# A change to a kernel

A Trainium2 kernel in Tile for eight cores. Each change is traced through the code before it is run; then its result is given, and at the end why.

## The inputs

From the reference program:

~~~python
kernel_name = 'mk_pixart_resid_d1_seqx_r2_bda9a6'
~~~

The reference program's inputs, by name, type and shape, before any split over the cores:

~~~text
x: bfloat16 [4, 1024, 512]
cond_1024: bfloat16 [4, 512]
ctx_1024: bfloat16 [4, 1024, 512]
L0_xcond_q_mu: bfloat16 [1, 1, 512]
L0_xcond_q_logsig: bfloat16 [1, 1, 512]
L0_xcond_lnkv_g: bfloat16 [512]
L0_xcond_lnkv_b: bfloat16 [512]
L0_xcond_lnq_g: bfloat16 [512]
L0_xcond_lnq_b: bfloat16 [512]
L0_xcond_lnm_g: bfloat16 [512]
L0_xcond_lnm_b: bfloat16 [512]
L0_xcond_lnp_g: bfloat16 [512]
L0_xcond_lnp_b: bfloat16 [512]
L0_xcond_wk: bfloat16 [512, 512]
L0_xcond_bk: bfloat16 [512]
L0_xcond_wv: bfloat16 [512, 512]
L0_xcond_bv: bfloat16 [512]
L0_xcond_wq: bfloat16 [512, 512]
L0_xcond_bq: bfloat16 [512]
L0_xcond_wu: bfloat16 [512, 512]
L0_xcond_bu: bfloat16 [512]
L0_xcond_w1: bfloat16 [512, 512]
L0_xcond_b1: bfloat16 [512]
L0_xcond_w2: bfloat16 [512, 512]
L0_xcond_b2: bfloat16 [512]
L0_ffn_w_router: bfloat16 [512]
L0_ffn_W_qkv: bfloat16 [1536, 512]
L0_ffn_W_out: bfloat16 [512, 512]
L0_ffn_g1: bfloat16 [512]
L0_ffn_g2: bfloat16 [512]
L0_ffn_W1: bfloat16 [1365, 512]
L0_ffn_W2: bfloat16 [1365, 512]
L0_ffn_W3: bfloat16 [512, 1365]
~~~

## The kernel

This version passes the check below. Parts that the changes do not touch are left out, as marked.

~~~python
import numpy as np
import ml_dtypes
from concourse import mybir, bass
from concourse.libnrt import TRN2_NUM_CORES_PER_NODE, PhysicalAddress, get_dma_mask_from_physical, logical_to_physical_core_id
from concourse.kernels.custom_comms.operand import DstId, remote_transfer
F32 = mybir.dt.float32
BF = mybir.dt.bfloat16
F16 = mybir.dt.float16
U32 = mybir.dt.uint32
A = mybir.AluOpType
AF = mybir.ActivationFunctionType
AX = mybir.AxisListType.X
NODE = TRN2_NUM_CORES_PER_NODE
LN_EPS = 1e-5
RMS_EPS = 1e-6
SC = float(np.float32(512.0 ** 0.5))
E_LOG = float(14 * np.log(2.0))
VS = float(2.0 ** 14)
EPS_A = 1e-8
NEG = -30000.0
def input_shard_spec():
    ab = ("core_a", "core_b")
    full = ("core_a", "core_b", "hbm")
    return {
        "x": (ab, "hbm", None),
        "cond_1024": (ab, None),
        "ctx_1024": (ab, "hbm", None),
        "L0_ffn_W_qkv": (full, None),
        "L0_ffn_W_out": (full, None),
        "L0_ffn_W3": (full, None),
    }
def _tables():
    p = np.arange(128)
    cols = []
    tie = []
# ... lines 36 to 39 left out
        for kb in range(4):
# ... lines 41 to 50 left out
        for kb in range(4):
# ... lines 52 to 55 left out
    return np.stack(cols), np.stack(tie)
def p2p(tc, cc, plan, after=None):
    for arm in tc.SwitchCoreId([mybir.EngineType.Pool], n=NODE):
        lg = arm.logical
        r = lg % 8
        taken = 0
        tr = []
        for src, dst, tgt, n, sem in plan(r):
            pd = logical_to_physical_core_id(lg - r + tgt, arm.node_id_4, trn_type="TRN2")
            free = get_dma_mask_from_physical(arm.pa.phys, pd) & ~taken
            mine = [e for e in range(16) if free >> e & 1][:n]
            assert len(mine) == n
            m = sum(1 << e for e in mine)
            taken |= m
            pa = PhysicalAddress.from_phys(pd)
            tr.append(remote_transfer(dst_ids=[DstId(rid=pa.rid, pnc=pa.pnc)], dma_engine_mask=m,
                                      remote_sem=sem.sem, src=src, dst=dst))
        cc.remote_dma_fused(tr)
        if after is not None and r == 0:
            after()
def kernel(tc, ins, outs):
    nc = tc.nc
    out = outs[0]
    V, S, G, PE = nc.vector, nc.scalar, nc.gpsimd, nc.tensor
    X = {k.replace("L0_xcond_", "").replace("L0_ffn_", "f_"): v for k, v in ins.items()}
# ... lines 81 to 87 left out
    with tc.sbuf_pool(name="const", bufs=1) as cp, \
# ... lines 89 to 97 left out
        def C(shape, dt, name):
            return cp.tile(shape, dt, name=name)
        def CA(shape, dt, name):
            return ap.tile(shape, dt, name=name)
        def CB(shape, dt, name):
            return bp.tile(shape, dt, name=name)
        def pa(name="pa"):
            return psA.tile([128, 512], F32, name=name, tag="pa")
        def row(n):
            return X[n].rearrange("(o d) -> o d", o=1)
        cur = [C]
        def bc(name, src, pool=None, eng=None):
            t = (pool or cur[0])([128, 512], BF, "bc_" + name)
            (eng or nc.sync).dma_start(out=t[:], in_=src.broadcast_to([128, 512]))
            return t
        cb = CA([128, 4, 512], BF, "cb")
        wkT = ap.tile([128, 4, 512], BF, name="wkT", tag="wkT")
        wqT = CA([128, 4, 512], BF, "wqT")
        wvT = CA([128, 4, 512], BF, "wvT")
        wu = CA([128, 4, 512], BF, "wu")
        xb = C([128, 4, 512], BF, "xb")
        idf = C([128, 128], F32, "idf")
        tcl = C([128, 280], F32, "tcl")
        rows = CA([32, 128], BF, "rows")
        w1 = CB([128, 4, 512], BF, "w1")
        w2 = CB([128, 4, 512], BF, "w2")
        sq_ = CB([128, 4, 192], BF, "sq_")
        so_ = CB([128, 4, 64], BF, "so_")
# ... lines 126 to 128 left out
        tlA = wp.tile([85, 2, 512], BF, name="tlA", tag="s2")
# ... lines 130 to 132 left out
        for q in range(2):
            nc.scalar.dma_start(out=cb[:, 2 * q:2 * q + 2, :], in_=ctxv[:, 2 * q:2 * q + 2, :])
        nc.sync.dma_start(out=idf[:], in_=ident[:, :])
        nc.sync.dma_start_transpose(out=wkT[:], in_=X["wk"][:, :])
        names = ["lnkv_g", "lnkv_b", "bk", "bv", "lnq_g", "lnm_b"]
        for i, n in enumerate(names):
            nc.gpsimd.dma_start(out=rows[4 * i:4 * i + 4, :], in_=X[n].rearrange("(c p) -> c p", p=128))
        q_ls = bc("qls", X["q_logsig"].rearrange("a b d -> (a b) d"), CA, nc.scalar)
        q_mu = bc("qmu", X["q_mu"].rearrange("a b d -> (a b) d"), CA, nc.scalar)
        nc.sync.dma_start_transpose(out=wqT[:], in_=X["wq"][:, :])
        nc.sync.dma_start(out=xb[:], in_=X["x"].rearrange("a (k p) d -> p (a k) d", p=128))
        nc.sync.dma_start_transpose(out=wvT[:], in_=X["wv"][:, :])
        nc.sync.dma_start(out=tcl[:], in_=tab[bass.ds(pid, 1), :, :].rearrange("o p c -> p (o c)"))
        nc.sync.dma_start(out=wu[:], in_=X["wu"].rearrange("(c p) j -> p c j", p=128))
        bu_r = bc("bu", row("bu"), CA)
        nc.sync.dma_start(out=w1[:], in_=X["w1"].rearrange("(c p) j -> p c j", p=128))
        nc.sync.dma_start(out=w2[:], in_=X["w2"].rearrange("(c p) j -> p c j", p=128))
        c2r = C([2, 512], BF, "c2r")
        nc.sync.dma_start(out=c2r[0:1, :], in_=row("b2"))
        nc.sync.dma_start(out=c2r[1:2, :], in_=X["cond_1024"][:, :])
        b1row = CA([2, 512], BF, "b1row")
        nc.sync.dma_start(out=b1row[:], in_=row("b1").broadcast_to([2, 512]))
        gm_r = bc("gm", row("lnm_g"))
        lg_r = bc("lnpg", row("lnp_g"))
        lb_r = bc("lnpb", row("lnp_b"))
        nc.sync.dma_start(out=tlA[:, 0, :], in_=X["f_W1"][1280:1365, :])
        nc.sync.dma_start(out=tlA[:, 1, :], in_=X["f_W2"][1280:1365, :])
        nc.sync.dma_start(out=t3in[:], in_=X["f_W3"][:, 1280:1365])
        nc.sync.dma_start(out=mask[:, 0:128], in_=trin[:, :])
        mhalf = C([128, 8], F32, "mhalf")
        V.memset(mhalf[:], -0.5)
# ... lines 164 to 166 left out
        V.memset(ones2[:], 1.0)
        onesf = C([128, 128], F32, "onesf")
        V.memset(onesf[:], 1.0)
        id16 = C([128, 128], F16, "id16")
        V.tensor_copy(id16[:], idf[:])
        idb = C([128, 128], BF, "idb")
        V.tensor_copy(idb[:], idf[:])
        def pt_tile():
            return psT.tile([128, 2, 4, 128], F16, name="PT", tag="PT")
        def rstd(ve, name):
            rs = sp.tile([128, 1], F32, name="rs" + name, tag="rs")
            G.tensor_tensor(rs[:], ve, mhalf[:, 0:1], op=A.pow)
            return rs
        def after(one, first):
            tc.add_manual_dep(one.ins, first.ins.name, mybir.DependencyInfo(mybir.DependencyClass.NoSync, mybir.DependencyReason.DATA), reason="order")
        def bn_pair(srcs, name):
            mv = C([128, 2, 2], F32, "mv" + name)
            for i, src in enumerate(srcs):
                st = sp.tile([128, 6], F32, name="st" + name, tag="st")
                bi = V.bn_stats(st[:], src)
                if name[0] == "x":
                    after(bi, xz_last)
                V.bn_aggr(mv[:, i, :], st[:])
            ve = C([128, 2], F32, "ve" + name)
# ... lines 191 to 194 left out
        def sq_ln(src, ssum, name):
            ss = sp.tile([128, 1], F32, name="ssq" + name, tag="ssq")
            jk = wp.tile([128, 512], BF, name="jk", tag="jk")
            sq = S.activation(jk[:], src, AF.Square, scale=float(512.0 ** -0.5), accum_out=ss[:])
            nm = sp.tile([128, 2], F32, name="nm" + name, tag="nm")
            V.tensor_scalar(nm[:, 0:1], ssum, -1.0 / 512, None, op0=A.mult)
            cc_ = V.tensor_scalar(nm[:, 1:2], nm[:, 0:1], nm[:, 0:1], LN_EPS, op0=A.mult, op1=A.subtract)
            ve = sp.tile([128, 1], F32, name="ve" + name, tag="ve")
            vi = V.tensor_scalar(ve[:], ss[:], nm[:, 1:2], None, op0=A.subtract)
            return nm[:, 0:1], rstd(ve[:], name), (sq, vi)
        def transpose_to(src16, dst_ap, name, eng):
            PT = pt_tile()
            for c in range(4):
                PE.transpose(PT[:, 0, c, :], src16[:, c * 128:(c + 1) * 128], id16[:])
            if eng == "v":
                return V.tensor_copy(dst_ap, PT[:, 0])
            return S.copy(dst_ap, PT[:, 0])
        zT = [CB([128, 4, 256], F16, "zT%d" % g) for g in range(2)]
        slots = [CB([128, 512], F32, "slots%d" % kb) for kb in range(4)]
        def make_z(kb, ssum, eng):
            nm, rs, (sq, vi) = sq_ln(slots[kb][:], ssum, "z")
            z = wp.tile([128, 512], F16, name="z", tag="z")
            zi = V.tensor_scalar(z[:], slots[kb][:], nm, rs[:], op0=A.add, op1=A.mult)
            g, kl = kb // 2, kb % 2
            zc = transpose_to(z, zT[g][:, :, kl * 128:(kl + 1) * 128], "z", eng)
            return sq, vi, zi, zc
        warm = sp.tile([128, 1], F32, name="warm", tag="warm")
        S.activation(warm[:], mhalf[:, 0:1], AF.Exp)
        pcol = psD.tile([128, 32], BF, name="pcol", tag="dn")
# ... lines 224 to 226 left out
        wps = psT.tile([128, 512], F32, name="warmp", tag="PT")
        for _ in range(9):
# ... lines 229 to 235 left out
        cbf = {n: colb[:, 4 * i:4 * i + 4] for i, n in enumerate(names)}
        M16 = CA([128, 4, 512], F16, "M16")
        N16 = ap.tile([128, 4, 512], F16, name="N16", tag="wkT")
        def fold(dst, lT, r):
            for i in range(4):
                p = pa("fold")
                for c in range(4):
                    PE.matmul(p[:], lhsT=lT[:, c, i * 128:(i + 1) * 128], rhs=r[:, c, :], start=c == 0, stop=c == 3)
                S.copy(dst[:, i, :], p[:])
        xinT = CA([128, 4, 512], F16, "xinT")
        def ctx_ln(pr):
            xp = psA.tile([128, 4, 2, 128], F16, name="xp", tag="pa")
            ln = bn_pair([cb[:, 2 * pr + i, :] for i in range(2)], "c%d" % pr)
            for i in range(2):
                nb = 2 * pr + i
                mu, rs = ln[i]
                xz = wp.tile([128, 512], F16, name="xz", tag="z1")
# ... lines 253 to 265 left out
        pbk = psD.tile([128, 8], F32, name="pbk", tag="dn")
# ... lines 267 to 273 left out
        KT = CB([128, 2, 4, 512], F16, "KT")
        Vp = CB([128, 8, 512], F16, "Vp")
        Kh = CA([128, 4, 512], F16, "Kh")
        Vh = CA([128, 4, 512], F16, "Vh")
        def both(cc, src, dst, k):
            p2p(tc, cc, lambda r: [(src, dst(r % 2), r, 8, cc.sems[k]), (src, dst(r % 2), r ^ 1, 8, cc.sems[k])])
        def kproj(cc):
            for j in range(4):
                p = pa("pj")
                for c in range(4):
                    PE.matmul(p[:], lhsT=M16[:, c, j * 128:(j + 1) * 128], rhs=xinT[:, c, :], start=c == 0, stop=c == 3)
                S.activation(Kh[:, j, :], p[:], AF.Identity, scale=col["lnq_g"][:, j:j + 1], bias=bKg[:, j:j + 1])
                if j % 2:
                    js = slice(j - 1, j + 1)
                    both(cc, Kh[:, js, :], lambda h: KT[:, h, js, :], 2 + j // 2)
        els = CA([128, 512], F32, "els")
        S.activation(els[:], q_ls[:], AF.Exp)
        def slot_init(kb):
            mu, rs = xst[kb]
            t = wp.tile([128, 512], F32, name="t", tag="t")
            V.scalar_tensor_tensor(t[:], xb[:, kb, :], mu, els[:], op0=A.subtract, op1=A.mult)
            ssum = sp.tile([128, 1], F32, name="ssum", tag="ssum")
            V.scalar_tensor_tensor(slots[kb][:], t[:], rs, q_mu[:], op0=A.mult, op1=A.add, accum_out=ssum[:])
            make_z(kb, ssum[:], "s")
        xst = bn_pair([xb[:, kb, :] for kb in range(2)], "x0") + bn_pair([xb[:, kb, :] for kb in range(2, 4)], "x1")
        gate = C([128, 1], F32, "gate")
        G.tensor_tensor(gate[:], xst[2][1], xst[3][1], op=A.add)
        SX = [[C([128, 2, 2, 2, 4], F32, "SX%d%d" % (it, q)) for q in range(2)] for it in range(3)]
        scx = C([128, 2, 4], F32, "scx")
        hrcv = C([128, 4, 256], F16, "hrcv")
        rrcv = C([128, 512], F16, "rrcv")
        drcv = C([128, 512], F16, "drcv")
        dum = C([128, 4], F16, "dum")
        V.memset(dum[:], 0.0)
        E = [CB([128, 8, 256], F16, "E%d" % g) for g in range(2)]
        z1T = [CB([128, 4, 256], F16, "z1T%d" % g) for g in range(2)]
        zlT = [CB([128, 4, 256], F16, "zlT%d" % g) for g in range(2)]
        geT = [CB([128, 4, 256], F16, "geT%d" % g) for g in range(2)]
        glT = [CB([128, 4, 256], F16, "glT%d" % g) for g in range(2)]
        b1r = C([2, 512], F16, "b1r")
        onesb = C([2, 128], BF, "onesb")
        V.memset(onesb[:], 1.0)
        t3s = C([85, 64], BF, "t3s")
        def pair(cc, src, dst, n, k):
            p2p(tc, cc, lambda r: [(src, dst, r ^ 1, n, cc.sems[k])])
            cc.wait_inc(cc.sems[k], n, acquire=[dst])
        def logits(it, g, pr, e0=None):
            L = psA.tile([128, 2, 256], F32, name="L", tag="pa")
            for i in range(2):
                nb = 2 * pr + i
                for c in range(4):
                    PE.matmul(L[:, i, :], lhsT=KT[:, nb // 4, c, nb % 4 * 128:nb % 4 * 128 + 128], rhs=zT[g][:, c, :], start=c == 0, stop=c == 3)
            q, o = pr // 2, 2 * (pr % 2)
            sx = SX[it][q]
            red = V.tensor_reduce(sx[:, 0, g, 0, o:o + 2], L[:], axis=AX, op=A.max)
            order = last[0] if g == 0 and it else None
            if order and pr < 3:
                after(red, order[pr][0])
            nb_ = sp.tile([128, 2], F32, name="nbias", tag="nbias")
            V.tensor_scalar(nb_[:], sx[:, 0, g, 0, o:o + 2], -SC, E_LOG, op0=A.mult, op1=A.add)
            for i in range(2):
                ex = S.activation(E[g][:, 2 * pr + i, :], L[:, i, :], AF.Exp, bias=nb_[:, i:i + 1], scale=SC, accum_out=sx[:, 0, g, 1, o + i:o + i + 1])
                if order and pr < 3 and i == 0:
                    after(ex, order[pr][1])
                if e0 is not None and i == 0:
                    after(ex, e0)
        last = [None, None]
        def scale_e(g, q, we):
            for i in range(4):
                nb = 4 * q + i
                op = V.tensor_scalar(E[g][:, nb, :], E[g][:, nb, :], we[:, g, i:i + 1], EPS_A * VS, op0=A.mult, op1=A.add)
            return op
        def weights(it, q):
            sx = SX[it][q]
            m_all = sx[:, :, :, 0, :].rearrange("p a g n -> p (a g) n")
            s_all = sx[:, :, :, 1, :].rearrange("p a g n -> p (a g) n")
            M = sp.tile([128, 4], F32, name="M", tag="M")
            mi = V.tensor_reduce(M[:], sx[:, :, :, 0, :].rearrange("p a g n -> p n (a g)"), axis=AX, op=A.max)
            d = sp.tile([128, 4, 4], F32, name="d", tag="d")
            V.tensor_tensor(d[:], m_all, M[:].rearrange("p (o n) -> p o n", o=1).broadcast_to([128, 4, 4]), op=A.subtract)
            e = sp.tile([128, 4, 4], F32, name="e", tag="e")
            e_op = S.activation(e[:], d[:], AF.Exp, scale=SC)
            if q:
                pre = sp.tile([128, 1], F32, name="pre", tag="pre")
                S.activation(pre[:], e[:, 0, 0:1], AF.Gelu)
            es = sp.tile([128, 4, 4], F32, name="es", tag="es")
            V.scalar_tensor_tensor(es[:], e[:], 1.0 / VS, s_all, op0=A.mult, op1=A.mult)
            ss = sp.tile([128, 4], F32, name="ss", tag="ss")
            V.tensor_reduce(ss[:], es[:].rearrange("p s n -> p n s"), axis=AX, op=A.add)
            rs = sp.tile([128, 4], F32, name="rS", tag="rS")
            V.reciprocal(rs[:], ss[:])
            we = sp.tile([128, 2, 4], F32, name="we", tag="we")
            V.tensor_tensor(we[:], e[:, 0:2, :], rs[:].rearrange("p (o n) -> p o n", o=1).broadcast_to([128, 2, 4]), op=A.mult)
            return we, e_op, scale_e(0, q, we)
        def upd():
            us = [pa("u") for _ in range(4)]
            dn = psD.tile([128, 4, 2], F32, name="dn", tag="dn")
            def lh(kb, nb):
                return E[kb // 2][:, nb, kb % 2 * 128:kb % 2 * 128 + 128]
            def den(kb, nb):
                q, i = nb // 4, nb % 4
                PE.matmul(dn[:, kb, q:q + 1], lhsT=lh(kb, nb), rhs=ones16[:, 0:1], start=i == 0, stop=i == 3)
            def num(kb, nb):
                PE.matmul(us[kb][:], lhsT=lh(kb, nb), rhs=Vp[:, nb, :], start=nb == 0, stop=nb == 7)
            for kb in range(4):
# ... lines 379 to 387 left out
            dd = sp.tile([128, 4], F32, name="dd", tag="dd")
            V.tensor_reduce(dd[:], dn[:], axis=AX, op=A.add)
            rd = sp.tile([128, 4], F32, name="rd", tag="rd")
            V.reciprocal(rd[:], dd[:])
            return us, rd
        def mlp_in(kb, u, rd, prev):
            s1 = bp.tile([128, 512], F32, name="s1", tag="s1_%d" % kb, bufs=1)
            ssum = sp.tile([128, 1], F32, name="ssum", tag="ssum")
            s1i = V.scalar_tensor_tensor(s1[:], u[:], rd[:, kb:kb + 1], slots[kb][:], op0=A.mult, op1=A.add, accum_out=ssum[:])
            nm, rs, (_, vi) = sq_ln(s1[:], ssum[:], "s1")
            tz = wp.tile([128, 512], F32, name="tz", tag="t")
            V.scalar_tensor_tensor(tz[:], s1[:], nm, gm_r[:], op0=A.add, op1=A.mult)
            z1 = wp.tile([128, 512], F16, name="z1", tag="z1")
            V.tensor_scalar(z1[:], tz[:], rs[:], None, op0=A.mult)
            zl = bp.tile([128, 512], F16, name="zl", tag="zl", bufs=2)
            zli = V.scalar_tensor_tensor(zl[:], tz[:], rs[:], z1[:], op0=A.mult, op1=A.subtract)
            if prev is not None:
                after(s1i, prev[0 if kb == 1 else 1])
                if kb == 1:
                    after(vi, prev[1])
            PT = pt_tile()
            for h_, zz in enumerate((z1, zl)):
                for c in range(4):
                    PE.transpose(PT[:, h_, c, :], zz[:, c * 128:(c + 1) * 128], id16[:])
            ks = slice(kb % 2 * 128, kb % 2 * 128 + 128)
            S.copy(z1T[kb // 2][:, :, ks], PT[:, 0])
            S.copy(zlT[kb // 2][:, :, ks], PT[:, 1])
            return s1, (vi, zli)
        def mlp_h(g):
            for fh in range(2):
                hp = psA.tile([128, 2, 256], F32, name="hp", tag="pa")
                for fi in range(2):
                    sl = slice((2 * fh + fi) * 128, (2 * fh + fi + 1) * 128)
                    PE.matmul(hp[:, fi, :], lhsT=b1r[:, sl], rhs=ones2[:], start=True, stop=False)
                    for c in range(4):
                        PE.matmul(hp[:, fi, :], lhsT=w1[:, c, sl], rhs=z1T[g][:, c, :], start=False, stop=False)
                        PE.matmul(hp[:, fi, :], lhsT=w1[:, c, sl], rhs=zlT[g][:, c, :], start=False, stop=c == 3)
                fs = slice(2 * fh, 2 * fh + 2)
                S.activation(geT[g][:, fs, :], hp[:], AF.Gelu)
                gf = bp.tile([128, 2, 256], F32, name="gf", tag="gf", bufs=2)
                S.activation(gf[:], hp[:], AF.Gelu)
                G.tensor_tensor(glT[g][:, fs, :], gf[:], geT[g][:, fs, :], op=A.subtract)
            if g:
                pre = sp.tile([128, 1], F32, name="pre", tag="pre")
                S.activation(pre[:], gf[:, 0, 0:1], AF.Exp)
        def mlp_o(it, kb, s1):
            wo = pa("wo")
            g, ks = kb // 2, slice(kb % 2 * 128, kb % 2 * 128 + 128)
            PE.matmul(wo[:], lhsT=onesb[:], rhs=c2r[:], start=True, stop=False)
            for f in range(4):
                PE.matmul(wo[:], lhsT=geT[g][:, f, ks], rhs=w2[:, f, :], start=False, stop=False)
            for f in range(4):
                PE.matmul(wo[:], lhsT=glT[g][:, f, ks], rhs=w2[:, f, :], start=False, stop=f == 3)
            s2 = wp.tile([128, 512], F32, name="s2", tag="s2")
            ssum = sp.tile([128, 1], F32, name="ssum", tag="ssum")
            V.scalar_tensor_tensor(s2[:], wo[:], 1.0, s1[:], op0=A.mult, op1=A.add, accum_out=ssum[:])
            nm, rs, (sq, vi) = sq_ln(s2[:], ssum[:], "s2")
            return s2, nm, rs, sq, vi
        def mlp_s(kb, st, x2=None):
            s2, nm, rs, sq, vi = st
            t = wp.tile([128, 512], F32, name="t", tag="t")
            ti = V.scalar_tensor_tensor(t[:], s2[:], nm, lg_r[:], op0=A.add, op1=A.mult)
            ssum2 = sp.tile([128, 1], F32, name="ssum2", tag="ssum2")
            if x2 is None:
                sl = V.scalar_tensor_tensor(slots[kb][:], t[:], rs[:], lb_r[:], op0=A.mult, op1=A.add, accum_out=ssum2[:])
            else:
                sl = V.scalar_tensor_tensor(x2[:], t[:], rs[:], x2[:], op0=A.mult, op1=A.add, accum_out=ssum2[:])
            return ssum2, ti, sl
        def keep_warm(n):
            w = psT.tile([128, 512], F32, name="warmp", tag="PT")
            for k in range(n):
                PE.matmul(w[:], lhsT=id16[:], rhs=KT[:, 0, 0, :], start=True, stop=True)
        def soft(it, cc, base, fill=None):
            for pr in range(4):
                logits(it, 0, pr)
            if fill:
                fill()
            logits(it, 1, 0)
            logits(it, 1, 1)
            pair(cc, SX[it][0][:, 0], SX[it][0][:, 1], 4, base)
            logits(it, 1, 2)
            w0, e0, op = weights(it, 0)
            logits(it, 1, 3, e0)
            pair(cc, SX[it][1][:, 0], SX[it][1][:, 1], 4, base + 1)
            keep_warm(10)
            scale_e(1, 0, w0)
            w1_, _, op = weights(it, 1)
            return scale_e(1, 1, w1_)
        def update(it):
            us, rd = upd()
            s1, pv = [None] * 4, None
            for kb in range(4):
                s1[kb], pv = mlp_in(kb, us[kb], rd, pv)
                if kb == 0:
                    keep_warm(6)
            for g in range(2):
                mlp_h(g)
                k0, k1 = 2 * g, 2 * g + 1
                a0 = mlp_o(it, k0, s1[k0])
                if it < 2:
                    b0, _, _ = mlp_s(k0, a0)
                    a1 = mlp_o(it, k1, s1[k1])
                    sq0, vz0, z0, _ = make_z(k0, b0[:], "s")
                    after(sq0, a1[3])
                    after(z0, a1[4])
                    b1, ti, sl = mlp_s(k1, a1)
                    after(ti, a1[4])
                    sqz, vz, zi, zc = make_z(k1, b1[:], "s")
                    last[0] = [(sl, sqz), (vz, sqz), (zi, zc)]
                else:
                    b0, _, _ = mlp_s(k0, a0, x2s[k0])
                    a1 = mlp_o(it, k1, s1[k1])
                    di = score(k0, b0)
                    after(di, a1[4])
                    b1, ti, _ = mlp_s(k1, a1, x2s[k1])
                    after(ti, a1[4])
                    score(k1, b1)
        def score(kb, ssum):
            x2 = x2s[kb]
            ss = sp.tile([128, 1], F32, name="ssqx", tag="ssq")
            jk = wp.tile([128, 512], BF, name="jk", tag="jk")
            S.activation(jk[:], x2[:], AF.Square, scale=float(512.0 ** -0.5), accum_out=ss[:])
            nm = C([128, 2], F32, "nmx%d" % kb)
            V.tensor_scalar(nm[:, 0:1], ssum[:], -1.0 / 512, None, op0=A.mult)
            V.tensor_scalar(nm[:, 1:2], nm[:, 0:1], nm[:, 0:1], LN_EPS, op0=A.mult, op1=A.subtract)
            junk = wp.tile([128, 512], F32, name="junk", tag="t")
            dot = sp.tile([128, 1], F32, name="dot", tag="dot")
            di = V.scalar_tensor_tensor(junk[:], x2[:], 1.0, wr_r[:], op0=A.mult, op1=A.mult, accum_out=dot[:])
            dt = sp.tile([128, 1], F32, name="dt", tag="dt")
            V.scalar_tensor_tensor(dt[:], nm[:, 0:1], swr[:], dot[:], op0=A.mult, op1=A.add)
            ve = sp.tile([128, 1], F32, name="vex", tag="ve")
            V.tensor_scalar(ve[:], ss[:], nm[:, 1:2], None, op0=A.subtract)
            G.tensor_tensor(rsx[:, kb:kb + 1], ve[:], mhalf[:, 0:1], op=A.pow)
            scis.append(V.tensor_tensor(scx[:, 0, kb:kb + 1], dt[:], rsx[:, kb:kb + 1], op=A.mult))
            nmx.append(nm)
            return di
        rsx = C([128, 4], F32, "rsx")
        swr = C([128, 1], F32, "swr")
        scis, nmx, x2s = [], [], []
        bV_ = []
        def vproj(cc):
            for nb in range(4):
                p = pa("pv")
                for c in range(4):
                    PE.matmul(p[:], lhsT=xinT[:, c, nb * 128:(nb + 1) * 128], rhs=N16[:, c, :], start=c == 0, stop=c == 3)
                V.tensor_tensor(Vh[:, nb, :], p[:], bV_[0][:], op=A.add)
                if nb % 2:
                    ns = slice(nb - 1, nb + 1)
                    both(cc, Vh[:, ns, :], lambda h: Vp[:, 4 * h + nb - 1:4 * h + nb + 1, :], 4 + nb // 2)
        with tc.collective(replica_groups=groups, shared_outs=[t[:] for t in SX[0]] + [KT[:], Vp[:], gate[:]], sems=6, alternate_barrier_sems=True) as cc:
            slot_init(0)
            slot_init(1)
            kproj(cc)
            slot_init(2)
            slot_init(3)
            fold(N16, wvT, wu)
            bvw = CA([128, 4, 128], BF, "bvw")
            V.tensor_copy(bvw[:], cbf["bv"].rearrange("p (c o) -> p c o", o=1).broadcast_to([128, 4, 128]))
            pbv = pa("pbv")
            for c in range(4):
                PE.matmul(pbv[:], lhsT=bvw[:, c, :], rhs=wu[:, c, :], start=c == 0, stop=c == 3)
            bV = CA([128, 512], F32, "bV")
            V.tensor_tensor(bV[:], pbv[:], bu_r[:], op=A.add)
            bV_.append(bV)
            for k in range(2):
                cc.wait_inc(cc.sems[2 + k], 16, acquire=[KT[:, h, 2 * k:2 * k + 2, :] for h in range(2)])
            soft0 = soft(0, cc, 0, lambda: vproj(cc))
            for k in range(2):
                cc.wait_inc(cc.sems[4 + k], 16, acquire=[Vp[:, 4 * h + 2 * k:4 * h + 2 * k + 2, :] for h in range(2)])
        nc.sync.dma_start_transpose(out=sq_[:], in_=X["f_W_qkv"][:, :])
        nc.sync.dma_start_transpose(out=so_[:], in_=X["f_W_out"][:, :])
        nc.sync.dma_start_transpose(out=s3_[:], in_=X["f_W3"][:, 0:1280])
        nc.sync.dma_start_transpose(out=s1_[:], in_=X["f_W1"][bass.ds(pid * 160, 160), :])
        nc.sync.dma_start_transpose(out=s2_[:], in_=X["f_W2"][bass.ds(pid * 160, 160), :])
        def hilo(dst, src, name):
            h = wp.tile([2, 512], F16, name=name + "_h", tag="z")
            V.tensor_copy(h[:], src)
            l = wp.tile([2, 512], F32, name=name + "_l", tag="s2")
            V.tensor_tensor(l[:], src, h[:], op=A.subtract)
            V.tensor_scalar(l[:], l[:], tcl[0:2, 10:11], None, op0=A.mult)
            V.scalar_tensor_tensor(dst, h[:], tcl[0:2, 9:10], l[:], op0=A.mult, op1=A.add)
        lb2 = CA([128, 4, 2], BF, "lb2")
        V.tensor_copy(lb2[:], cbf["lnm_b"].rearrange("p (c o) -> p c o", o=1).broadcast_to([128, 4, 2]))
        pb = pa("pb")
        for c in range(4):
            PE.matmul(pb[0:2, :], lhsT=lb2[:, c, :], rhs=w1[:, c, :], start=c == 0, stop=c == 3)
        b1s = wp.tile([2, 512], F32, name="b1s", tag="t")
        after(V.tensor_tensor(b1s[:], pb[0:2, :], b1row[:], op=A.add), soft0)
        hilo(b1r[:], b1s[:], "b1v")
        pam.__exit__(None, None, None)
        pgm = tc.sbuf_pool(name="gatp", bufs=1)
        gp = pgm.__enter__()
        qkvT = gp.tile([128, 4, 1536], BF, name="qkvT")
        woT = gp.tile([128, 4, 512], BF, name="woT")
        w1T = gp.tile([128, 4, 1376], BF, name="w1T")
        w2T = gp.tile([128, 4, 1376], BF, name="w2T")
        w3T = gp.tile([128, 11, 512], BF, name="w3T")
        gat = gp.tile([128, 7, 4, 512], BF, name="gat")
        cur[0] = lambda s_, d_, n_: gp.tile(s_, d_, name=n_)
        wr_r = bc("wr", row("f_w_router"))
        g1_r = bc("g1", row("f_g1"))
        g2_r = bc("g2", row("f_g2"))
        V.tensor_reduce(swr[:], wr_r[:], axis=AX, op=A.add)
        mi = V.tensor_scalar(mask[:, 128:256], onesf[:], tcl[:, 0:1], None, op0=A.mult)
        after(mi, soft0)
        p12 = psD.tile([128, 8, 88], BF, name="p12", tag="dn")
        for w_ in range(2):
            for c in range(4):
                PE.transpose(p12[:, 4 * w_ + c, 0:85], tlA[:, w_, c * 128:(c + 1) * 128], idb[0:85, 0:85])
        after(V.tensor_copy(w1T[:, :, 1280:1365], p12[:, 0:4, 0:85]), soft0)
        after(V.tensor_copy(w2T[:, :, 1280:1365], p12[:, 4:8, 0:85]), soft0)
        p3 = psD.tile([128, 64], BF, name="p3", tag="dn")
        PE.transpose(p3[0:85, :], t3in[:], idb[0:64, 0:64])
        V.tensor_copy(t3s[:], p3[0:85, :])
        ffw = [(qkvT[:], sq_[:]), (woT[:], so_[:]), (w3T[:, 0:10, :], s3_[:]), (w1T[:, :, 0:1280], s1_[:]), (w2T[:, :, 0:1280], s2_[:]),
               (w3T[0:85, 10:11, :], t3s[:].rearrange("p (c i) -> p c i", c=1))]
        shared = [t[:] for a in SX[1:] for t in a] + [t[:] for t in (scx, hrcv, rrcv, drcv, gat, dum, qkvT, woT, w1T, w2T, w3T)]
        with tc.collective(replica_groups=groups, shared_outs=shared, sems=14, alternate_barrier_sems=True) as cc:
            fsum, fsum2 = 0, 0
            for k in (0, 1, 2, 5):
                fsum += cc.remote_dma_broadcast_einops(ffw[k][0], ffw[k][1], remote_sem=cc.sems[9], repeat="R p c i -> S p c (R i)")
            for kb in range(4):
                x2 = gp.tile([128, 512], F32, name="x2_%d" % kb)
                G.tensor_tensor(x2[:], lb_r[:], xb[:, kb, :], op=A.add)
                x2s.append(x2)
            update(0)
            for it in range(1, 3):
# ... lines 615 to 619 left out
            pbm.__exit__(None, None, None)
            pcm = tc.sbuf_pool(name="ffnp", bufs=1, side="right")
            fp = pcm.__enter__()
            def F(shape, dt, name):
                return fp.tile(shape, dt, name=name)
            iota16 = F([128, 256], F16, "iota16")
            G.tensor_copy(iota16[:], tcl[:, 16:272])
            tie = F([128, 5, 512], BF, "tie")
            nc.sync.dma_start(out=tie[:], in_=tabt[bass.ds(pid, 1), :, :, :].rearrange("o p k c -> p (o k) c"))
            ob = F([128, 4, 512], BF, "ob")
            h16 = F([128, 4, 512], F16, "h16")
            rw16 = F([128, 4, 512], F16, "rw16")
            pair(cc, scx[:, 0], scx[:, 1], 4, 4)
            rkh = F([128, 2, 4], F32, "rkh")
            P = F([128, 4, 256], F16, "P")
            def ranks(hh):
                pr_ = pa("prow")
                for kb in range(4):
                    dg = fp.tile([128, 128], F32, name="dg", tag="dg", bufs=8)
                    V.tensor_scalar(dg[:], idf[:], scx[:, hh, kb:kb + 1], None, op0=A.mult)
                    PE.matmul(pr_[:, kb * 128:(kb + 1) * 128], lhsT=onesf[:], rhs=dg[:], start=True, stop=True)
                for kb in range(4):
                    junk = wp.tile([128, 512], BF, name="junk2", tag="jk")
                    V.scalar_tensor_tensor(junk[:], pr_[:], scx[:, 0, kb:kb + 1], tie[:, 4 if hh else kb, :], op0=A.subtract, op1=A.is_gt, accum_out=rkh[:, hh, kb:kb + 1])
                    if hh == 1 and kb == 0:
                        w = psT.tile([128, 512], F32, name="warmp", tag="PT")
                        for _ in range(7):
                            PE.matmul(w[:], lhsT=idb[:], rhs=junk[:], start=True, stop=True)
            r2 = sp.tile([128, 4], F32, name="r2", tag="r2")
            r2i = V.tensor_tensor(r2[:], rsx[:], rsx[:], op=A.mult)
            ve1 = sp.tile([128, 4], F32, name="ve1", tag="ve1")
            V.tensor_scalar(ve1[:], r2[:], -LN_EPS, 1.0 + RMS_EPS, op0=A.mult, op1=A.add)
            r1 = F([128, 4], F32, "r1")
            G.tensor_tensor(r1[:], ve1[:], mhalf[:, 0:4], op=A.pow)
            xls = []
            for kb in range(4):
                nr_ = sp.tile([128, 1], F32, name="nr_", tag="nr_")
                V.tensor_tensor(nr_[:], nmx[kb][:, 0:1], rsx[:, kb:kb + 1], op=A.mult)
                xl = F([128, 512], F32, "xl%d" % kb)
                xi = S.activation(xl[:], x2s[kb][:], AF.Identity, scale=rsx[:, kb:kb + 1], bias=nr_[:])
                xg = F([128, 512], F32, "xg%d" % kb)
                after(xi, scis[3])
                after(G.tensor_tensor(xg[:], xl[:], g1_r[:], op=A.mult), scis[3])
                S.activation(h16[:, kb, :], xg[:], AF.Copy, scale=r1[:, kb:kb + 1])
                xls.append(xl)
            for kb in range(4):
                S.copy(rw16[:, kb, :], xls[kb][:])
            ranks(0)
            ranks(1)
            rk = F([128, 4], F32, "rk")
            V.tensor_tensor(rk[:], rkh[:, 0, :], rkh[:, 1, :], op=A.add)
            for kb in range(4):
                V.tensor_scalar(P[:, kb, :], iota16[:], rk[:, kb:kb + 1], None, op0=A.is_equal)
            hsnd = F([128, 4, 256], F16, "hsnd")
            hown = F([128, 4, 256], F16, "hown")
            for c2_ in range(2):
                ph = pa("ph")
                for ci in range(2):
                    c = 2 * c2_ + ci
# ... lines 679 to 688 left out
            for oth in (1, 0):
                pw = pa("pw")
                for kb in range(4):
                    PE.matmul(pw[:], lhsT=P[:, kb, oth * 128:(oth + 1) * 128], rhs=rw16[:, kb, :], start=kb == 0, stop=kb == 3)
                if oth:
                    S.copy(rsnd[:], pw[:])
                else:
                    S.copy(xown[:], pw[:])
            pair(cc, rsnd[:], rrcv[:], 16, 6)
            cc.wait_inc(cc.sems[9], fsum, acquire=[t[:] for t in (qkvT, woT, w3T)])
            cc.wait_inc(cc.sems[13], fsum2, acquire=[w1T[:], w2T[:]])
            hT = F([128, 4, 256], F16, "hT")
            V.tensor_tensor(hT[:], hown[:], hrcv[:], op=A.add)
            QT = F([128, 4, 128], F16, "QT")
            KT2 = F([128, 4, 256], F16, "KT2")
            V2 = F([128, 2, 512], F16, "V2")
            pq = pa("pq")
            for j in range(4):
                for c in range(4):
# ... lines 708 to 719 left out
            def att_scores(h0):
                pe_ = fp.tile([128, 2, 256], F16, name="pexp", tag="pexp", bufs=3)
                msk = fp.tile([128, 2, 256], F32, name="msk", tag="msk", bufs=3)
                for i in range(2):
                    h = h0 + i
                    j, hh = h // 4, h % 4
                    psc = pa("psc")
                    PE.matmul(psc[:, 0:256], lhsT=QT[32 * hh:32 * hh + 32, j, :], rhs=KT2[32 * hh:32 * hh + 32, j, :], start=True, stop=True)
                    ti = V.tensor_tensor_reduce(out=msk[:, i, :], in0=psc[:, 0:256], in1=mask[:], scale=-aT, scalar=3.0e38, op0=A.add, op1=A.min, accum_out=mx[:, h:h + 1])
                    S.activation(pe_[:, i, :], msk[:, i, :], AF.Exp, bias=mx[:, h:h + 1], scale=-1.0, accum_out=sm[:, h:h + 1])
                return pe_, ti
            def att_out(h0, pe_, ti):
                PT = pt_tile()
# ... lines 733 to 735 left out
                pT = fp.tile([128, 4, 128], F16, name="pT", tag="pT", bufs=2)
                ci = V.tensor_copy(pT[:], PT[:, 0])
                if ti is not None:
                    after(ci, ti)
                for i in range(2):
                    h = h0 + i
# ... lines 742 to 745 left out
            for t_ in range(2):
                pv = pa("pv2")
                for c in range(4):
                    PE.matmul(pv[:], lhsT=hT[:, c, t_ * 128:(t_ + 1) * 128], rhs=qkvT[:, c, 1024:1536], start=c == 0, stop=c == 3)
                S.copy(V2[:, t_, :], pv[:])
            po = pa("po")
            for h0 in range(0, 16, 2):
                att_out(h0, cur_[0], nxt[1] if nxt else None)
                cur_ = nxt
                nxt = att_scores(h0 + 4) if h0 + 4 < 16 else None
            xs = xown
            xsi = G.tensor_tensor(xs[:], xown[:], rrcv[:], op=A.add)
            for kb in range(4):
                after(G.tensor_tensor(x2s[kb][:], x2s[kb][:], xls[kb][:], op=A.add), xsi)
            rsm = F([128, 16], F32, "rsm")
            V.reciprocal(rsm[:], sm[:])
            o16 = fp.tile([128, 512], F16, name="o16", tag="o16")
            V.tensor_tensor(o16[:].rearrange("p (h e) -> p h e", h=16), po[:].rearrange("p (h e) -> p h e", h=16),
                            rsm[:].rearrange("p (h o) -> p h o", o=1).broadcast_to([128, 16, 32]), op=A.mult)
            oT = F([128, 4, 128], F16, "oT")
            transpose_to(o16, oT[:], "o", "v")
            px = pa("px")
            for c in range(4):
                PE.matmul(px[:], lhsT=oT[:, c, :], rhs=woT[:, c, :], start=c == 0, stop=c == 3)
            w = psT.tile([128, 512], F32, name="warmp", tag="PT")
            for _ in range(10):
                PE.matmul(w[:], lhsT=idb[:], rhs=woT[:, 0, :], start=True, stop=True)
            y = F([128, 512], F32, "y")
            V.tensor_tensor(y[:], px[:], xs[:], op=A.add)
            ssq = F([128, 1], F32, "ssq")
            jk = wp.tile([128, 512], BF, name="jk", tag="jk")
            S.activation(jk[:], y[:], AF.Square, accum_out=ssq[:])
            xa = F([128, 512], F32, "xa")
            S.copy(xa[:], px[:])
            ve = sp.tile([128, 1], F32, name="ve2", tag="ve")
            V.tensor_scalar(ve[:], ssq[:], 1.0 / 512, RMS_EPS, op0=A.mult, op1=A.add)
            r2 = rstd(ve[:], "rms2")
            h2 = fp.tile([128, 512], F16, name="h2", tag="o16")
# ... lines 784 to 787 left out
            for fb in range(3):
                fs = list(range(4 * fb, min(4 * fb + 4, 11)))
                pu, pv = pa("pu"), pa("pvv")
                for w_, p_ in ((w1T, pu), (w2T, pv)):
                    for k_, f in enumerate(fs):
                        n = min(128, 1365 - f * 128)
                        for c in range(4):
                            PE.matmul(p_[0:n, k_ * 128:(k_ + 1) * 128], lhsT=w_[:, c, f * 128:f * 128 + n], rhs=h2T[:, c, :], start=c == 0, stop=c == 3)
                segs = [(0, len(fs), 128)] if fb < 2 else [(0, 2, 128), (2, 3, 85)]
                for a_, b_, n in segs:
                    sl = slice(a_ * 128, b_ * 128)
                    th = wp.tile([128, 512], F32, name="th", tag="t")
                    S.activation(th[0:n, sl], pu[0:n, sl], AF.Tanh, scale=0.5)
                    t2 = wp.tile([128, 512], F32, name="t2", tag="s2")
                    V.scalar_tensor_tensor(t2[0:n, sl], th[0:n, sl], 1.0, pu[0:n, sl], op0=A.add, op1=A.mult)
                    V.tensor_tensor(gT[0:n, 4 * fb + a_:4 * fb + b_, :].rearrange("p f k -> p (f k)"), t2[0:n, sl], pv[0:n, sl], op=A.mult)
            PTs = F([128, 2, 4, 128], F16, "PTs")
            PT = pt_tile()
            for blk in range(2):
                for kb in range(4):
                    PE.transpose(PT[:, blk, kb, :], P[:, kb, blk * 128:(blk + 1) * 128], id16[:])
                S.copy(PTs[:, blk], PT[:, blk])
            p3o = pa("p3o")
            for f in range(11):
                n = min(128, 1365 - f * 128)
# ... lines 813 to 816 left out
            for kb in range(4):
# ... lines 818 to 822 left out
                p2p(tc, cc, lambda r: [(ob[:, kb], gat[:, r - 1, kb], 0, 8, sem)] if r else [(ones16[:, 0:1], dum[:, kb:kb + 1], 0, 8, sem)],
                    after=lambda: cc.wait_inc(sem, 64, acquire=[gat[:, :, kb], dum[:, kb:kb + 1]]))
        ov = out.rearrange("b (h k p) d -> p (b h) k d", h=2, k=4, p=128)
        with tc.If(pid == 0):
# ... lines 827 to 832 left out
~~~

## The check

Each version is built for the chip and then run in the instruction-level simulator with its race detector on. The run must end, and the outputs must be finite and agree with the reference within bounds. A version can fail by a data race, a semaphore race, a deadlock, NaN or inf, wrong values, a read of memory that it has not written, or a refusal by the build. The simulator fills memory that was never written with NaN and refuses most reads of bytes that still belong to an earlier tile. Tile gives a tile its slot at its first write; tiles of one tag take their slots in the order in which the code first writes them, while other ready work may be reordered; a deadlock over slots is found when the kernel is built. The race detector takes semaphore waits and drains, with what follows from them, as order. Queue order serves between TensorE's matmuls and transposes, except in the row-tile case below; on another engine it does not order a compute instruction's write after an earlier compute instruction's read, whatever the distance. It also counts as data races, when nothing orders them, two engines on one PSUM bank and 32-partition quadrant, reads included; two matmuls from different row tiles of one tiling mode into one bank and quadrant; and two Pool instructions in which different Q7 cores both read or both write the same 16 partitions, the cores being counted from each operand's start partition. A wait on an engine's compute instruction covers its earlier compute instructions. Most reads of SBUF or PSUM bytes last written under another tensor's name are refused, padding included.

## Change 1, to the kernel above

~~~diff
--- before.py
+++ after.py
@@ -147,9 +147,8 @@
         bu_r = bc("bu", row("bu"), CA)
         nc.sync.dma_start(out=w1[:], in_=X["w1"].rearrange("(c p) j -> p c j", p=128))
         nc.sync.dma_start(out=w2[:], in_=X["w2"].rearrange("(c p) j -> p c j", p=128))
-        c2r = C([2, 512], BF, "c2r")
-        nc.sync.dma_start(out=c2r[0:1, :], in_=row("b2"))
-        nc.sync.dma_start(out=c2r[1:2, :], in_=X["cond_1024"][:, :])
+        b2_r = bc("b2", row("b2"), CA)
+        cd_r = bc("cond", X["cond_1024"], CA)
         b1row = CA([2, 512], BF, "b1row")
         nc.sync.dma_start(out=b1row[:], in_=row("b1").broadcast_to([2, 512]))
         gm_r = bc("gm", row("lnm_g"))
@@ -311,8 +310,8 @@
         geT = [CB([128, 4, 256], F16, "geT%d" % g) for g in range(2)]
         glT = [CB([128, 4, 256], F16, "glT%d" % g) for g in range(2)]
         b1r = C([2, 512], F16, "b1r")
-        onesb = C([2, 128], BF, "onesb")
-        V.memset(onesb[:], 1.0)
+        c2b = C([128, 512], F32, "c2b")
+        G.tensor_tensor(c2b[:], b2_r[:], cd_r[:], op=A.add)
         t3s = C([85, 64], BF, "t3s")
         def pair(cc, src, dst, n, k):
             p2p(tc, cc, lambda r: [(src, dst, r ^ 1, n, cc.sems[k])])
@@ -433,9 +432,8 @@
         def mlp_o(it, kb, s1):
             wo = pa("wo")
             g, ks = kb // 2, slice(kb % 2 * 128, kb % 2 * 128 + 128)
-            PE.matmul(wo[:], lhsT=onesb[:], rhs=c2r[:], start=True, stop=False)
             for f in range(4):
-                PE.matmul(wo[:], lhsT=geT[g][:, f, ks], rhs=w2[:, f, :], start=False, stop=False)
+                PE.matmul(wo[:], lhsT=geT[g][:, f, ks], rhs=w2[:, f, :], start=f == 0, stop=False)
             for f in range(4):
                 PE.matmul(wo[:], lhsT=glT[g][:, f, ks], rhs=w2[:, f, :], start=False, stop=f == 3)
             s2 = wp.tile([128, 512], F32, name="s2", tag="s2")
@@ -480,6 +478,9 @@
                 s1[kb], pv = mlp_in(kb, us[kb], rd, pv)
                 if kb == 0:
                     keep_warm(6)
+                if kb % 2:
+                    for k in (kb - 1, kb):
+                        after(G.tensor_tensor(s1[k][:], s1[k][:], c2b[:], op=A.add), pv[1])
             for g in range(2):
                 mlp_h(g)
                 k0, k1 = 2 * g, 2 * g + 1
@@ -498,9 +499,9 @@
                     b0, _, _ = mlp_s(k0, a0, x2s[k0])
                     a1 = mlp_o(it, k1, s1[k1])
                     di = score(k0, b0)
-                    after(di, a1[4])
                     b1, ti, _ = mlp_s(k1, a1, x2s[k1])
                     after(ti, a1[4])
+                    after(di, ti)
                     score(k1, b1)
         def score(kb, ssum):
             x2 = x2s[kb]
@@ -510,7 +511,7 @@
             nm = C([128, 2], F32, "nmx%d" % kb)
             V.tensor_scalar(nm[:, 0:1], ssum[:], -1.0 / 512, None, op0=A.mult)
             V.tensor_scalar(nm[:, 1:2], nm[:, 0:1], nm[:, 0:1], LN_EPS, op0=A.mult, op1=A.subtract)
-            junk = wp.tile([128, 512], F32, name="junk", tag="t")
+            junk = wp.tile([128, 512], F32, name="junk", tag="jd", bufs=1)
             dot = sp.tile([128, 1], F32, name="dot", tag="dot")
             di = V.scalar_tensor_tensor(junk[:], x2[:], 1.0, wr_r[:], op0=A.mult, op1=A.mult, accum_out=dot[:])
             dt = sp.tile([128, 1], F32, name="dt", tag="dt")
@@ -524,13 +525,19 @@
         rsx = C([128, 4], F32, "rsx")
         swr = C([128, 1], F32, "swr")
         scis, nmx, x2s = [], [], []
-        bV_ = []
         def vproj(cc):
+            bvw = CA([128, 4, 128], BF, "bvw")
+            V.tensor_copy(bvw[:], cbf["bv"].rearrange("p (c o) -> p c o", o=1).broadcast_to([128, 4, 128]))
+            pbv = pa("pbv")
+            for c in range(4):
+                PE.matmul(pbv[:], lhsT=bvw[:, c, :], rhs=wu[:, c, :], start=c == 0, stop=c == 3)
+            bV = CA([128, 512], F32, "bV")
+            V.tensor_tensor(bV[:], pbv[:], bu_r[:], op=A.add)
             for nb in range(4):
                 p = pa("pv")
                 for c in range(4):
                     PE.matmul(p[:], lhsT=xinT[:, c, nb * 128:(nb + 1) * 128], rhs=N16[:, c, :], start=c == 0, stop=c == 3)
-                V.tensor_tensor(Vh[:, nb, :], p[:], bV_[0][:], op=A.add)
+                V.tensor_tensor(Vh[:, nb, :], p[:], bV[:], op=A.add)
                 if nb % 2:
                     ns = slice(nb - 1, nb + 1)
                     both(cc, Vh[:, ns, :], lambda h: Vp[:, 4 * h + nb - 1:4 * h + nb + 1, :], 4 + nb // 2)
@@ -541,14 +548,6 @@
             slot_init(2)
             slot_init(3)
             fold(N16, wvT, wu)
-            bvw = CA([128, 4, 128], BF, "bvw")
-            V.tensor_copy(bvw[:], cbf["bv"].rearrange("p (c o) -> p c o", o=1).broadcast_to([128, 4, 128]))
-            pbv = pa("pbv")
-            for c in range(4):
-                PE.matmul(pbv[:], lhsT=bvw[:, c, :], rhs=wu[:, c, :], start=c == 0, stop=c == 3)
-            bV = CA([128, 512], F32, "bV")
-            V.tensor_tensor(bV[:], pbv[:], bu_r[:], op=A.add)
-            bV_.append(bV)
             for k in range(2):
                 cc.wait_inc(cc.sems[2 + k], 16, acquire=[KT[:, h, 2 * k:2 * k + 2, :] for h in range(2)])
             soft0 = soft(0, cc, 0, lambda: vproj(cc))
@@ -632,15 +631,22 @@
             pair(cc, scx[:, 0], scx[:, 1], 4, 4)
             rkh = F([128, 2, 4], F32, "rkh")
             P = F([128, 4, 256], F16, "P")
-            def ranks(hh):
+            def diag(hh):
+                dgs = []
+                for kb in range(4):
+                    dg = fp.tile([128, 128], F32, name="dg", tag="dg", bufs=8)
+                    di = V.tensor_scalar(dg[:], idf[:], scx[:, hh, kb:kb + 1], None, op0=A.mult)
+                    dgs.append(dg)
+                return dgs, di
+            def ranks(hh, dgs, first=None):
                 pr_ = pa("prow")
                 for kb in range(4):
-                    dg = fp.tile([128, 128], F32, name="dg", tag="dg", bufs=8)
-                    V.tensor_scalar(dg[:], idf[:], scx[:, hh, kb:kb + 1], None, op0=A.mult)
-                    PE.matmul(pr_[:, kb * 128:(kb + 1) * 128], lhsT=onesf[:], rhs=dg[:], start=True, stop=True)
+                    PE.matmul(pr_[:, kb * 128:(kb + 1) * 128], lhsT=onesf[:], rhs=dgs[kb][:], start=True, stop=True)
                 for kb in range(4):
                     junk = wp.tile([128, 512], BF, name="junk2", tag="jk")
-                    V.scalar_tensor_tensor(junk[:], pr_[:], scx[:, 0, kb:kb + 1], tie[:, 4 if hh else kb, :], op0=A.subtract, op1=A.is_gt, accum_out=rkh[:, hh, kb:kb + 1])
+                    ji = V.scalar_tensor_tensor(junk[:], pr_[:], scx[:, 0, kb:kb + 1], tie[:, 4 if hh else kb, :], op0=A.subtract, op1=A.is_gt, accum_out=rkh[:, hh, kb:kb + 1])
+                    if first is not None and kb == 1:
+                        after(ji, first)
                     if hh == 1 and kb == 0:
                         w = psT.tile([128, 512], F32, name="warmp", tag="PT")
                         for _ in range(7):
@@ -664,8 +670,10 @@
                 xls.append(xl)
             for kb in range(4):
                 S.copy(rw16[:, kb, :], xls[kb][:])
-            ranks(0)
-            ranks(1)
+            dg0, _ = diag(0)
+            dg1, di1 = diag(1)
+            ranks(0, dg0, di1)
+            ranks(1, dg1)
             rk = F([128, 4], F32, "rk")
             V.tensor_tensor(rk[:], rkh[:, 0, :], rkh[:, 1, :], op=A.add)
             for kb in range(4):
@@ -769,7 +777,7 @@
                 PE.matmul(px[:], lhsT=oT[:, c, :], rhs=woT[:, c, :], start=c == 0, stop=c == 3)
             w = psT.tile([128, 512], F32, name="warmp", tag="PT")
             for _ in range(10):
-                PE.matmul(w[:], lhsT=idb[:], rhs=woT[:, 0, :], start=True, stop=True)
+                PE.matmul(w[:], lhsT=oT[:, 0, :], rhs=woT[:, 0, :], start=True, stop=True)
             y = F([128, 512], F32, "y")
             V.tensor_tensor(y[:], px[:], xs[:], op=A.add)
             ssq = F([128, 1], F32, "ssq")
~~~

### Trace

1. The hunks in order.
 - `c2r` goes. `b2_r` and `cd_r` become [128,512] BF tiles in `ap`, filled by broadcast DMAs on sync.
 - `onesb` goes. `c2b` [128,512] F32 in const is written by Pool from those two rows.
 - `mlp_o` loses its bias matmul; the first `geT` matmul takes `start=f == 0`.
 - `update` adds Pool in-place adds `s1[k] += c2b` after each odd kb, ordered behind `pv[1]`.
 - In `update(2)`, `after(di, a1[4])` becomes `after(di, ti)`.
 - The score `junk` moves from tag "t" to tag "jd", bufs=1.
 - `bvw`, `pbv` and `bV` move into `vproj`.
 - `ranks` is split into `diag` and `ranks`, with a new edge from the kb=1 `ji` to `di1`.
 - The warm matmul takes `oT` in place of `idb`.

2. `b2_r`, `cd_r`. The old code read `X["cond_1024"][:, :]` into one partition of 512, so the row is [1,512] and broadcasts to [128,512] as `row("b2")` does. A source may repeat; each destination element is named once. `c2b` reads both tiles under their own names after their DMAs, and Tile gives the waits. The `ap` tiles go away at `pam.__exit__`, long after in code, and the release depends on the Pool reader. `c2b` itself is in const, so update(1) and update(2) may still read it.

3. Pool legality. `G.tensor_tensor(c2b...)` and the `s1` adds take SBUF operands only, all starting at partition 0, 128 partitions. Core k therefore touches partitions 16k to 16k+15 in each of them and in its neighbours (`pow`, the `glT` subtract), so no two Q7 cores meet on one partition group.

4. Does the bias reach the result exactly once? Before: s2 = (b2 + cond + geT·w2 + glT·w2) + s1. Now: s2 = (geT·w2 + glT·w2) + (s1 + b2 + cond). At kb=1 the loop runs for k=0,1, and at kb=3 for k=2,3: four adds per update. `mlp_in` reads `s1` for Square and `tz` before the add in code order, so the normalised input stays free of the bias. The only difference is fp32 rounding.

5. Can the Pool add overtake those readers? ScalarE Square and VectorE `tz` read `s1` first, and Pool then writes: a tracked WAR on the same tile, with semaphores across engines. `pv[1]` is `zli` of that odd kb, and the edge to it is NoSync, but data safety does not rest on it. `mlp_o` reads `s1[:]` on VectorE after the add: a tracked RAW. In the next update, `s1i` takes the slot of `s1_%d` (bufs=1) only after the tile's release, which covers the Pool access and the `mlp_o` read.

6. PSUM in `mlp_o`. Without the bias matmul, f=0 has start=True and clears the written bits of the whole bank; f=1..3 and the four `glT` matmuls accumulate, and f=3 stops. `wo` is a full 2 KiB bank of [128,512] F32, so no other open group shares it. No stale bits remain.

7. Edge `after(di, ti)`: `di` is traced before `ti`. Is there a cycle? `ti` needs `s2` and `nm` from `mlp_o(k1)`, both written ahead of `score(k0)`, plus a "t" slot. With `junk` left in "t", the k1 `t` could have stood behind `junk` in tag order, and `junk` behind `ti`. The move to "jd" removes that: "t" now runs t(k0), t(k1), and t(k0) is released by its `sl`. Does anything else tie `ti` to `score(k0)`? `ss`, `jk` and `ve` are written without `di`; "dot" and "dt" have only score tiles. The second `sl` needs an `ssum2` slot, whose k0 reader is the `nm` op, not `di`. No path leads from `di` back to `ti`. Scheduling happens when the context closes, so an edge to a later-traced instruction can be a plain graph edge.

8. Tag "jd", bufs=1: `di` of k0, k1, k2, k3 write in code order. Across groups, `di`(k0=2) waits on its own `ti`, which does not need a later junk. Each release follows its single writer, so the slot always comes free.

9. `vproj` runs once, as `fill` in `soft(0)`, while `ap` is open. `bvw` is written from `cbf["bv"]` before `pbv` reads it; `pbv` holds one "pa" slot until `bV` is added; the four `pv` tiles follow. `bV` is written before the first `Vh` add. No L tile of pr=0..3 is held beyond its Exp, so the rotation of "pa" is not blocked. The removed block held no wait; `Vh` still goes out through the same `both` calls with sems 4 and 5, 16 increments each.

10. `diag`: eight `dg` tiles against bufs=8, so all fit at once. dg0 reads `scx[:, 0]`, dg1 reads `scx[:, 1]`, acquired by the earlier `pair(cc, scx[:, 0], scx[:, 1], 4, 4)`. `ji` at kb=1 waits on the last dg1; dg1 needs no `ji`, and the peer's send needs only its own scores. No cross-core cycle. The matmuls still use `dgs[0..3]` at columns 0..511.

11. The warm matmul uses `oT` F16 [128,128] with `woT` BF, the pairing the px matmul already has; `oT` is written before it by `transpose_to`, and `w` is never read.

12. Space. Const grows 2048 − 1024 − 256 = 768 bytes, wp 2048 for "jd", `ap` 2048. `ap` gives way to `gatp`, whose printed tiles come to 89600 bytes, far above the printed `ap` tiles, so the 2048 there should not set the peak. With `gatp` 89600 and `bp` near 81.7 KB, const near 19 KB leaves about 22 KB of about 208 KiB for wp and sp. One set of wp tags is 7168 bytes; the pools' bufs stand in lines left out, so the total cannot be formed. The 2816 bytes stay the open risk.

13. Weighing: no race, cycle or unwritten read follows from the printed lines. The riskiest new access is the Pool in-place write of `s1` between its ScalarE and VectorE readers; the tracked dependencies on `s1[:]` close it. The edge to a later-traced `ti` is the riskiest ordering, and tag "jd" closes it. A pass is the forecast, with a build refusal for space as the main alternative.

Verdict before the run: it passes the check (chance of passing: 80 in 100).

### Result

The version passed the check.

## Why change 1 passed

A near version deadlocked:

~~~text
concourse.bass_interp.DeadlockException: Deadlock detected!
Tile s2_3789 (needed by I-3791, InstTensorScalarPtr from kernel.py::441) is waiting for a slot of tag 's2' (without tag= or offset=, a tile's tag is its name) of pool 'work' (bufs=2); all of that tag's slots are held by s2_3659, s2_3763.
If the tiles on a line above must be live at the same time, raise bufs= for their tag or give some of them another tag.
Core 0, ins I-3680, InstTensorScalarPtr from kernel.py::516 deadlocked waiting for instruction I-3688, InstTensorScalarPtr from kernel.py::447 to start in instruction I-3680
[cut]
~~~

From that version to this one:

~~~diff
--- before.py
+++ after.py
@@ -512,5 +512,5 @@
             V.tensor_scalar(nm[:, 0:1], ssum[:], -1.0 / 512, None, op0=A.mult)
             V.tensor_scalar(nm[:, 1:2], nm[:, 0:1], nm[:, 0:1], LN_EPS, op0=A.mult, op1=A.subtract)
-            junk = wp.tile([128, 512], F32, name="junk", tag="t")
+            junk = wp.tile([128, 512], F32, name="junk", tag="jd", bufs=1)
             dot = sp.tile([128, 1], F32, name="dot", tag="dot")
             di = V.scalar_tensor_tensor(junk[:], x2[:], 1.0, wr_r[:], op0=A.mult, op1=A.mult, accum_out=dot[:])
~~~

The place that could break most easily is `after(di, ti)` in `update(2)`. It holds `di` of `score(k0, b0)` behind the later-traced `ti` of `mlp_s(k1, a1, x2s[k1])`.

It holds because `junk` has its own slot: `tag="jd", bufs=1`. The near version kept `tag="t"`, which the `t` of `mlp_s` also uses. Tiles of one tag are first written in code order, so `t`(k1) stood behind `junk`(k0), while `di`, which first writes that `junk`, waited for `ti`, the first write of `t`(k1). That is a cycle whatever the slot count, so the hint to raise bufs would not help.

The message names the edge's half of it, and the tag's half follows from the order rule: I-3680 at `kernel.py::516`, which is the `di` line in the diff, waits for I-3688 at `kernel.py::447` to start, which matches `ti`. The `s2` line is a consequence. Likely s2_3659 is k1's `s2`, still unread by `ti`, with group 1's two `s2` tiles after it, one in the other slot and one waiting.

The deciding rule, first writes of a tag in code order, is from the check's text. In the passing kernel before the change, the edge was `after(di, a1[4])`, which needs no "t" slot.

On a chip. No chip run of this version is shown, and a pass in the simulator leaves that open.

The trace in hindsight. The forecast was right. Step 7 decided it: it states that with `junk` left in "t", "the k1 `t` could have stood behind `junk` in tag order, and `junk` behind `ti`", which is the near version's cycle. Step 8 is sound for "jd".

Step 12's "`bp` near 81.7 KB" agrees with the code: the printed `bp` tiles total 77824 bytes, and `s1_`, `s2_` and `s3_`, whose declarations are left out, add 1280 bytes each if they are `bp` tiles in BF of the shapes their transposes fill, which makes 81664. Its other sums recount: 768, 2048, 89600, 7168, 2816. Its doubt about space is settled by the build. The edge doubt of step 13 is settled too.

To carry over. When a change adds a scheduling edge that holds an instruction behind a later-traced one, list the tag of the tile each first writes. If both share a tag, its code order runs against the edge and they deadlock.
